# A change to a kernel

A Trainium2 kernel in raw Bass. Each change is traced through the code before it is run; then its result is given, and at the end why.

## The inputs

From the reference program:

~~~python
kernel_name = 'mk_vit_tower_d1_tok_img768_r4_17024e'
~~~

The reference program's inputs, by name, type and shape:

~~~text
x: float32 [16, 3, 96, 96]
L0_tok_ln_weight: float32 [3840]
L0_tok_ln_bias: float32 [3840]
L0_tok_proj_weight: float32 [192, 3840]
L0_tok_proj_bias: float32 [192]
L0_attn_w_qkv: float32 [192, 2304]
L0_attn_scale: float32 [12]
L0_attn_w_out: float32 [768, 192]
L0_attn_b_out: float32 [192]
L0_ffn_Ws: float32 [192, 9]
L0_ffn_bs: float32 [9]
L0_ffn_W1: float32 [9, 192, 768]
L0_ffn_b1: float32 [9, 768]
L0_ffn_W2: float32 [9, 768, 192]
L0_ffn_b2: float32 [9, 192]
~~~

## The kernel

This version passes the check below. Parts that the changes do not touch are left out, as marked.

~~~python
import numpy as np
import concourse.bass as bass
from concourse import mybir
from contextlib import ExitStack
B, C, IMG, PATCH, SIDE = 16, 3, 96, 16, 6
N = SIDE * SIDE
TOK = B * N
D = 192
DH = D // 2
XL = 8
PIX = C * PATCH * 2
HALO = 4 * C * PATCH // XL
ROWS = PIX + HALO
SHIFTS = 5
PATCH_DIM = PATCH * PATCH * C * SHIFTS
HEADS, HD = 12, 64
INNER = HEADS * HD
HP = HEADS // 2
KEEP = int(N * 0.75)
assert N - 1 - KEEP == 8
PAIRS = B // 2
PT = 2 * N
EXP, FF = 9, 768
# ... lines 24 to 30 stand in the diff
def rows(t):
    return min(P, TOK - t * P)
# ... lines 33 to 39 stand in the diff
def constants():
    t = np.zeros((P, CONST_W), np.float32)
    def col(n):
        return t[:, CONST[n][0]:CONST[n][1]]
    col("ident")[:] = np.eye(P)
    col("upper")[:] = np.triu(np.ones((P, P)), 1)
    for p in range(P):
        if p % 64 < N:
            col("diag")[p, p % 64] = -BIG
# ... lines 49 to 57 stand in the diff
    cnt[:, 1:, :] += 1
    cnt[:, :-1, :] += 1
    col("count")[:PIX] = cnt.reshape(PIX, XL)
    col("count")[PIX:ROWS] = 1
    return t
def build(nc, xk, pk, ph, lnw, lnb, pb, wqkv, scale, wout, bout, ws, bs, w1, b1, w2, b2, b1c, consts, out):
    fp32 = mybir.dt.float32
    u32 = mybir.dt.uint32
    i32 = mybir.dt.int32
# ... lines 67 to 74 stand in the diff
        def sem(name):
            return ctx.enter_context(nc.semaphore(name))
        A_W = 2 * EXP * FF + EXP * FM * D
        region = sb("region", [P, A_W])
        at = 0
# ... lines 80 to 86 left out
        pw = take(SHIFTS * XL * D, "p (f s d) -> p f s d", f=SHIFTS, s=XL)
# ... lines 88 to 92 left out
        w1a = region[:, 0:EXP * FF].rearrange("p (e f) -> p e f", e=EXP)
        w1b = region[:, EXP * FF:2 * EXP * FF].rearrange("p (e f) -> p e f", e=EXP)
        w2s = region[:, 2 * EXP * FF:A_W].rearrange("p (e m d) -> p e m d", e=EXP, m=FM)
        cst = sb("cst", [P, CONST_W])
        def const(n, p0=0, p1=P):
            return cst[p0:p1, CONST[n][0]:CONST[n][1]]
        ones = sb("ones", [P, P])
        half = sb("half", [P, 1])
# ... lines 101 to 107 stand in the diff
        b1_s = sb("b1_s", [P, FM])
        scq = sb("scq", [P, HP])
        bias = sb("bias", [P, D])
# ... lines 111 to 124 stand in the diff
        work = sb("work", [P, 6912])
        at = 0
        def take2(width, shape, **kw):
            nonlocal at
            v = work[:, at:at + width].rearrange(shape, **kw)
            at += width
            return v
# ... lines 132 to 137 left out
        mx = take2(HEADS * 8, "p (h n) -> p h n", h=HEADS)
        se = take2(N, "p (h n) -> p h n", h=1)
        rowm = take2(HEADS, "p (h n) -> p h n", h=HEADS)
# ... lines 141 to 155 stand in the diff
        ls = sb("ls", [P, TT, 1])
        pr = sb("pr", [P, TT, 1])
# ... lines 158 to 160 left out
        oh = sb("oh", [P, TT, EXP])
        routed = sb("routed", [P, TT, 1])
# ... lines 163 to 169 stand in the diff
        base = sb("base", [P, 1, 8])
        rb = sb("rb", [P, TT, 8])
        rb2 = sb("rb2", [P, TT, 8])
        slot = sb("slot", [P, TT, 1])
# ... lines 174 to 184 stand in the diff
        lnw_in, cst_in, ph_in, wq_in, wo_in, small_in = (sem(f"{n}_in") for n in (
            "lnw", "cst", "halo_w", "wqkv", "wout", "small"))
        pw_in = [sem(f"pw_in{f}") for f in range(SHIFTS)]
        w1_in, w2_in, wc_in = sem("w1_in"), sem("w2_in"), sem("common_w_in")
        set_up, pads, zeroed = sem("ones_set"), sem("pads_zeroed"), sem("blocks_zeroed")
        xsum_done, sqsum_done = sem("pixel_sums"), sem("square_sums")
        mean_mm, xc_done, sq_done, var_mm, bias_mm, bias_ev = (sem(n) for n in (
            "mean_mm", "centred", "squared", "var_mm", "bias_mm", "bias_ev"))
        fold, first_w, var_ev, rs_done, proj_mm = (sem(n) for n in (
# ... lines 194 to 197 left out
        qk_mm, v_mm, s_mm, t_mm, av_mm = (sem(n) for n in (
            "qk_mm", "v_mm", "s_mm", "pT_mm", "av_mm"))
        qk_ev, v_ev, d_ev, t_ev, o_ev = (sem(n) for n in (
            "qk_ev", "v_ev", "dots_ev", "pT_ev", "oT_ev"))
        top8, dropped, se_sum, se_done, logit, rmax, shifted, expd, summed, invd, probs = (sem(n) for n in (
            "top8", "dropped", "se_sum", "se_done", "logits_ready", "row_max", "shifted", "exp_done",
            "row_sum", "row_inv", "probs_ready"))
        zeros_out = sem("zero_rows_written")
# ... lines 206 to 221 stand in the diff
        block = ctx.enter_context(nc.Block())
        @block.sync
        def _(sp):
            sp.dma_start(cst[:, :], consts).then_inc(cst_in, 16)
            for i in range(4):
                sp.dma_start(xs[0:ROWS, 2 * i:2 * i + 2], xk[:, 2 * i:2 * i + 2]).then_inc(x_in[i], 16)
            sp.dma_start(lnw_s[0:ROWS], lnw).then_inc(lnw_in, 16)
            sp.dma_start(lnb_s[0:ROWS], lnb).then_inc(lnw_in, 16)
            for f in range(SHIFTS):
                sp.dma_start(pw[0:PIX, f], pk[:, f]).then_inc(pw_in[f], 16)
                if f == 0:
                    sp.dma_start(pw[PIX:ROWS, 0], ph).then_inc(ph_in, 16)
            sp.dma_start(rowv[0:1, 0:D], pb).then_inc(small_in, 16)
            sp.dma_start(rowv[0:1, D:2 * D], bout).then_inc(small_in, 16)
            sp.dma_start(rowv[0:1, 3 * D:], bs).then_inc(small_in, 16)
            sp.dma_start(scq[:, :], scale).then_inc(small_in, 16)
            sp.dma_start(ws_s[:, :, :], ws).then_inc(small_in, 16)
            sp.dma_start(b2_s[:, :], b2).then_inc(small_in, 16)
# ... lines 240 to 251 stand in the diff
            sp.dma_start(w2s[:, 0], w2[:, 0]).then_inc(wc_in, 16)
            sp.dma_start(w1a[0:DH, 1:EXP], w1[0:DH, 1:EXP]).then_inc(w1_in, 16)
            sp.dma_start(w1b[0:DH, 1:EXP], w1[DH:D, 1:EXP]).then_inc(w1_in, 16)
# ... lines 255 to 272 stand in the diff
            pe.wait_ge(xsum_done, XL)
            for half_ in range(2):
                nc.tensor.matmul(ps[0:ROWS, half_, 0:288], ones[0:ROWS, 0:ROWS],
# ... lines 276 to 278 left out
            for f in range(SHIFTS):
                pe.wait_ge(pw_in[f], 16)
                if f == 0:
# ... lines 282 to 291 stand in the diff
            def transposes(t, ready, bank):
                pe.wait_ge(hn_done, ready)
                for k in range(2):
                    mm = nc.tensor.transpose(ps[0:DH, bank, k * P:k * P + rows(t)],
                                             hn[0:rows(t), t, k * DH:(k + 1) * DH],
                                             const("ident", 0, rows(t))[:, 0:rows(t)])
                mm.then_inc(hT_mm, 1)
            for t in range(TT):
                if t == 4:
                    pe.wait_ge(h_done, 1)
                for s in range(XL):
                    mm = nc.tensor.matmul(ps[0:rows(t), PROJ_BANK[t], 0:D],
                                          xc[0:ROWS, s, t * P:t * P + rows(t)], weff[0:ROWS, s, :],
                                          start=(s == 0), stop=(s == XL - 1))
                mm.then_inc(proj_mm, 1)
                if t == 0:
                    pe.wait_ge(sqsum_done, XL)
                    for u in range(TT):
                        mm = nc.tensor.matmul(ps[0:rows(u), 3, u:u + 1], sqsum[0:ROWS, 0, u * P:u * P + rows(u)],
# ... lines 311 to 316 stand in the diff
            pe.wait_ge(hT_ev, 2)
            transposes(3, 4, 0)
            pe.wait_ge(wq_in, 16)
            def qk(half_, m):
                for which in range(2):
                    n = (half_ * HP + m) * 2 + which
                    wait(pe, qk_ev, n - 3)
                    for k in range(2):
                        mm = nc.tensor.matmul(ps[:, (2, 3, 0, 1)[n % 4], 0:288],
# ... lines 326 to 329 left out
            def probs_T(s):
                pe.wait_ge(probs, 2 * s + 2)
                for c, bank in enumerate((0, 1, 7)):
                    for g in range(4):
                        mm = nc.tensor.transpose(ps[:, bank, g * P:(g + 1) * P],
# ... lines 335 to 346 left out
            def values(s):
                wait(pe, v_ev, s)
                for c in range(2):
                    for k in range(2):
                        for b in range(2):
                            c0 = s * PT + b * N
                            mm = nc.tensor.matmul(ps[64 * b:64 * b + 64, 2 + c, 0:384], hnT[:, k, c0:c0 + 64],
                                                  wq_s[:, k, 2 * INNER + c * 384:2 * INNER + (c + 1) * 384],
                                                  start=(k == 0), stop=(k == 1))
                mm.then_inc(v_mm, 1)
# ... lines 357 to 380 left out
            pe.wait_ge(qk_ev, 4 * HP)
            dots(2)
            values(0)
            values(1)
            for s in range(3, PAIRS + 1):
# ... lines 386 to 393 stand in the diff
            def out_proj(t):
                pe.wait_ge(o_ev, min(PAIRS, (t * P + rows(t) + PT - 1) // PT))
                wait(pe, h2_done, t - 1)
# ... lines 397 to 426 left out
            for m in range(FM):
# ... lines 428 to 431 left out
                for half_ in range(2):
                    for k, w in enumerate((w1a, w1b)):
                        mm = nc.tensor.matmul(ps[:, m % 2 * 2 + half_, 0:288], w[0:DH, 0, m * P:(m + 1) * P],
                                              xnT[:, k, half_ * 288:half_ * 288 + 288],
# ... lines 436 to 451 stand in the diff
                mm = nc.tensor.transpose(ps[0:EXP, (7 if t < 4 else 5), t % 4 * P:t % 4 * P + P], cmix[:, t, :], const("ident"))
            mm.then_inc(cT_mm, 1)
            pe.wait_ge(c1_ev, FM)
            for t in range(TT):
                if t >= 2:
                    pe.wait_ge(acc_a, t - 1)
                    pe.wait_ge(acc_b, t - 1)
                for m in range(FM):
                    mm = nc.tensor.matmul(ps[0:rows(t), t % 2, 0:D], hcT[:, m, t * P:t * P + rows(t)],
                                          w2s[:, 0, m, :], start=(m == 0), stop=(m == FM - 1))
                mm.then_inc(c2_mm, 1)
                if t == 0:
                    pe.wait_ge(cT_ev, 2)
                nc.tensor.matmul(ps[0:rows(t), 2 + t % 2, 0:D], cT[0:EXP, t, 0:rows(t)], b2_s[:, :],
                                 start=True, stop=True).then_inc(b2_mm, 1)
            pe.wait_ge(texp_done, 1)
# ... lines 468 to 537 stand in the diff
            for s in range(XL):
# ... lines 539 to 548 left out
            for half_ in range(2):
                dve.wait_ge(mean_mm, half_ + 1)
                c0 = half_ * 288
                nc.vector.scalar_tensor_tensor(
# ... lines 553 to 555 left out
                    .then_inc(xc_done, 1)
            dve.wait_ge(first_w, XL)
            for f in range(1, SHIFTS):
# ... lines 559 to 561 left out
                for s in range(XL):
                    c = f * XL + s
                    ins = nc.vector.scalar_tensor_tensor(
# ... lines 565 to 570 stand in the diff
                    nc.vector.tensor_scalar(sqsum[0:ROWS, 0, :], sq[0:ROWS, 0, :], cnt[:, 0:1], None, ALU.mult)\
                        .then_inc(sqsum_done, 1)
                else:
                    dve.wait_ge(sqsum_done, s)
                    nc.vector.scalar_tensor_tensor(out=sqsum[0:ROWS, 0, :], in0=sq[0:ROWS, s, :],
# ... lines 576 to 582 stand in the diff
                                    ALU.mult, ALU.add).then_inc(var_ev, 1)
            dve.wait_ge(rs_done, 2)
            chain = 0
            def norm(t, which, chain):
# ... lines 587 to 589 left out
                nc.vector.bn_aggr(mv[0:n, t, :], st[0:n, t, :]).then_inc(ln_chain, 1)
# ... lines 591 to 593 left out
                return chain + 2
# ... lines 595 to 601 stand in the diff
                n = rows(t)
                dve.wait_ge(proj_mm, t + 1)
                nc.vector.scalar_tensor_tensor(out=h[0:n, t, :], in0=ps[0:n, PROJ_BANK[t], 0:D],
                                               scalar=rs[0:n, t, :], in1=bias[0:n, :], op0=ALU.mult,
                                               op1=ALU.add).then_inc(h_done, 1)
# ... lines 607 to 675 left out
            def link(ins):
                nonlocal n_route
                n_route += 1
                ins.then_inc(route, 1)
                dve.wait_ge(route, n_route)
# ... lines 681 to 685 left out
            nc.vector.tensor_tensor(out=le[:, :, :], in0=lg[:, :, :], in1=lm[:, :, :].broadcast_to([P, TT, EXP]),
                                    op=ALU.subtract).then_inc(lsub, 1)
            for t in range(TT):
                ins = nc.vector.max(out=mx8[:, t, :], in_=lg[:, t, :])
            link(ins)
            for t in range(TT):
                ins = nc.vector.max_index(out=ix8[:, t, :], in_max=mx8[:, t, :], in_values=lg[:, t, :])
            link(ins)
            link(nc.vector.tensor_copy(ixf[:, :, :], ix8[:, :, 0:1]))
            nc.vector.tensor_tensor(out=oh[:, :, :], in0=ixf[:, :, :].broadcast_to([P, TT, EXP]),
# ... lines 696 to 701 stand in the diff
            link(nc.vector.reciprocal(pr[:, :, :], ls[:, :, :]))
            link(nc.vector.tensor_tensor(out=pe_w[:, :, :], in0=pr[:, :, :], in1=routed[:, :, :], op=ALU.mult))
            link(nc.vector.tensor_scalar(ome[:, :, :], pe_w[:, :, :], -1.0, 1.0, ALU.mult, ALU.add))
            nc.vector.tensor_tensor(out=cmix[:, :, 1:EXP], in0=oh[:, :, 1:EXP],
                                    in1=pe_w[:, :, :].broadcast_to([P, TT, EXP - 1]), op=ALU.mult)\
                .then_inc(cm_done, 1)
# ... lines 708 to 714 stand in the diff
            link(nc.vector.tensor_tensor(out=prod[:, :, :],
                                         in0=ntile[:, :, :].rearrange("p e o -> p o e").broadcast_to([P, 8, 8]),
                                         in1=const("tri").rearrange("p (e k) -> p e k", e=8), op=ALU.mult))
# ... lines 718 to 724 stand in the diff
            link(nc.vector.tensor_tensor(out=rb2[:, :, :], in0=rb[:, :, :], in1=oh[:, :, 1:EXP], op=ALU.mult))
# ... lines 726 to 736 stand in the diff
            dve.wait_ge(cT_mm, 1)
# ... lines 738 to 740 left out
            for t in range(TT):
                n = rows(t)
                dve.wait_ge(c2_mm, t + 1)
                nc.vector.scalar_tensor_tensor(out=acc[0:n, t, :], in0=ps[0:n, t % 2, 0:D], scalar=ome[0:n, t, :],
                                               in1=h[0:n, t, :], op0=ALU.mult, op1=ALU.add).then_inc(acc_a, 1)
                dve.wait_ge(b2_mm, t + 1)
# ... lines 747 to 781 stand in the diff
            act.wait_ge(pw_in[0], 16)
# ... lines 783 to 786 left out
            act.wait_ge(xc_done, 2)
            for s in range(XL):
                nc.scalar.activation(sq[0:ROWS, s, :], xc[0:ROWS, s, :], ACT.Square).then_inc(sq_done, 1)
            def hT_out(i, t, bank, to):
                act.wait_ge(hT_mm, i + 1)
                n = rows(t)
                nc.scalar.activation(to[:, :, t * P:t * P + n],
                                     ps[0:DH, bank, 0:2 * P].rearrange("p (k n) -> p k n", k=2)[:, :, 0:n],
                                     ACT.Copy).then_inc(hT_ev, 1)
# ... lines 796 to 848 left out
            act.wait_ge(lsub, 1)
            nc.scalar.activation(le[:, :, :], le[:, :, :], ACT.Exp).then_inc(le_exp, 1)
            for m in range(FM):
                act.wait_ge(c1_mm, m + 1)
# ... lines 853 to 884 stand in the diff
                                    op=ALU.pow).then_inc(rs_done, 1)
            nc.gpsimd.tensor_tensor(out=rs[0:64, 4, :], in0=var[0:64, 4, :], in1=half[0:64, :],
                                    op=ALU.pow).then_inc(rs_done, 1)
            def rstd(i, t):
                pool.wait_ge(ve_done, i + 1)
                n = rows(t)
                nc.gpsimd.tensor_tensor(out=rl[0:n, t, :], in0=ve[0:n, t, :], in1=half[0:n, :],
# ... lines 892 to 898 stand in the diff
                pool.wait_ge(se_done, s + 1)
                wait(pool, probs, 2 * s - 2)
                nc.gpsimd.tensor_tensor(out=rr[par], in0=se.broadcast_to([P, HEADS, N]), in1=rr[par],
                                        op=ALU.subtract).then_inc(logit, 1)
            def normalise(s, par):
                pool.wait_ge(expd, s + 1)
                pool.wait_ge(invd, s + 1)
                pool.wait_ge(logit, min(PAIRS, s + 2) if isinstance(s, int) else s + 2)
# ... lines 907 to 920 left out
            normalise(PAIRS - 1, 1)
# ... lines 922 to 942 stand in the diff
    import concourse.bacc as bacc
# ... lines 944 to 962 left out
        to = ((0, 0), (0, 1), (0, -1), (1, 0), (-1, 0))
# ... lines 964 to 970 left out
        table = np.zeros((ROWS, SHIFTS, XL), body.dtype)
# ... lines 972 to 990 left out
    arrays = {f"{k}_dram": whole(v) for k, v in arrays.items()}
# ... lines 992 to 998 stand in the diff
~~~

## The check

Each version is built for the chip and then run in the instruction-level simulator with its race detector on. The run must end, and the outputs must be finite and agree with the reference within bounds. A version can fail by a data race, a semaphore race, a deadlock, NaN or inf, wrong values, a read of memory that it has not written, or a refusal by the build. The simulator fills memory that was never written with NaN and refuses most reads of bytes that still belong to an earlier tile. The race detector takes semaphore waits and drains, with what follows from them, as order. Queue order serves between TensorE's matmuls and transposes, except in the row-tile case below; on another engine it does not order a compute instruction's write after an earlier compute instruction's read, whatever the distance. It also counts as data races, when nothing orders them, two engines on one PSUM bank and 32-partition quadrant, reads included; two matmuls from different row tiles of one tiling mode into one bank and quadrant; and two Pool instructions in which different Q7 cores both read or both write the same 16 partitions, the cores being counted from each operand's start partition. A wait on an engine's compute instruction covers its earlier compute instructions. Most reads of SBUF or PSUM bytes last written under another tensor's name are refused, padding included.

## Change 1, to the kernel above

~~~diff
--- before.py
+++ after.py
@@ -24,7 +24,12 @@
 FM = FF // 128
 P = 128
 TT = (TOK + P - 1) // P
-SEL = TOK // P + (EXP - 1)
+GS = 64
+GROUPS = (TOK + (EXP - 1) * (GS - 1)) // GS
+TILES = (GROUPS + 1) // 2
+SLOTS = TILES * P
+STEPS = (TOK + GS - 1) // GS
+ROW = D + 2
 BIG = 1e30
 EPS = 1e-5
 PROJ_BANK = (4, 5, 6, 1, 4)
@@ -33,7 +38,7 @@
 CONST = {}
 _at = 0
 for _n, _w in (("ident", P), ("upper", P), ("diag", N), ("diag_out", N), ("tri", 64), ("iota", EXP),
-               ("steps", 40), ("tile", SEL), ("spare", TT), ("count", XL)):
+               ("steps", 8 * STEPS), ("group", 2 * TILES), ("spare", TT), ("token", TT), ("count", XL)):
     CONST[_n] = (_at, _at + _w)
     _at += _w
 CONST_W = _at
@@ -49,9 +54,10 @@
             col("diag_out")[p, N - 1 - p % 64] = -3 * BIG
     col("tri")[:] = np.tril(np.ones((8, 8))).reshape(-1)
     col("iota")[:] = np.arange(EXP)
-    col("steps")[:] = np.tile(np.arange(5) * P, 8)
-    col("tile")[:] = np.arange(SEL)
-    col("spare")[:] = SEL * P + np.arange(P)[:, None] + P * np.arange(TT)
+    col("steps")[:] = np.tile(np.arange(STEPS) * GS, 8)
+    col("group")[:] = np.arange(2 * TILES)
+    col("token")[:] = np.arange(P)[:, None] + P * np.arange(TT)
+    col("spare")[:] = SLOTS + col("token")
     cnt = np.ones((C, PATCH, PATCH))
     cnt[:, :, 1:] += 1
     cnt[:, :, :-1] += 1
@@ -67,8 +73,8 @@
     ALU = mybir.AluOpType
     ACT = mybir.ActivationFunctionType
     AX = mybir.AxisListType
-    xg_dram = nc.dram_tensor("xg_scratch", (SEL * P + TT * P, D), fp32).ap()
-    yg_dram = nc.dram_tensor("yg_scratch", (SEL * P, D), fp32).ap()
+    xg_dram = nc.dram_tensor("xg_scratch", (SLOTS + TT * P, ROW), fp32).ap()
+    acc_dram = nc.dram_tensor("acc_scratch", (TOK + 1, D), fp32).ap()
     with ExitStack() as ctx:
         def sb(name, shape, dt=fp32):
             return ctx.enter_context(nc.sbuf_tensor(name, shape, dt))
@@ -101,7 +107,8 @@
         lnw_s = sb("lnw_s", [P, SHIFTS * XL])
         lnb_s = sb("lnb_s", [P, SHIFTS * XL])
         rowv = sb("rowv", [1, 3 * D + EXP])
-        wq_s = sb("wq_s", [DH, 2, 3 * INNER])
+        wq_all = sb("wq_s", [P, 6 * INNER])
+        wq_s = wq_all[0:DH, :].rearrange("p (k n) -> p k n", k=2)
         wo_s = sb("wo_s", [P, HP, D])
         ws_s = sb("ws_s", [DH, 2, EXP])
         b2_s = sb("b2_s", [EXP, D])
@@ -111,14 +118,14 @@
         var = sb("var", [P, TT, 1])
         rs = sb("rs", [P, TT, 1])
         h = sb("h", [P, TT, D])
-        hn = sb("hn", [P, TT, D])
+        hn = sb("hn", [P, TT, ROW])
         st = sb("st", [P, TT, 6])
         mv = sb("mv", [P, TT, 2])
         ve = sb("ve", [P, TT, 1])
         rl = sb("rl", [P, TT, 1])
         hnT = sb("hnT", [DH, 2, TOK + 64])
         xnT = hnT
-        qT = sb("qT", [P, HP, TOK + 64])
+        qT = sb("qT", [P, HP, TOK + 64])[:, :, :]
         kT = sb("kT", [P, HP, TOK])
         oT = kT
         hcT = oT[:, :, :]
@@ -141,15 +148,22 @@
         sums = take2(HEADS, "p (h n) -> p h n", h=HEADS)
         inv = take2(HEADS, "p (h n) -> p h n", h=HEADS)
         pblk = [sb(f"pblk{i}", [P, HEADS, P]) for i in range(2)]
+        assert at <= 5000
+        thirty2 = work[:, 5800:5800 + P]
+        bias4 = work[:, 6000:6000 + D]
+        empty = work[:, 5000:5000 + SLOTS // 2 // P * ROW].rearrange("p (a d) -> p a d", d=ROW)
         at = 0
         xg = [take2(D, "p (a d) -> p a d", a=1) for _ in range(2)]
         xT = [take2(2 * P, "p (k n) -> p k n", k=2) for _ in range(2)]
         hs = [take2(FF, "p (m n) -> p m n", m=FM) for _ in range(2)]
         hT = [take2(FF, "p (m n) -> p m n", m=FM) for _ in range(2)]
         ys = [take2(D, "p (a d) -> p a d", a=1) for _ in range(2)]
+        ag = [take2(D, "p (a d) -> p a d", a=1) for _ in range(2)]
         acc = take2(TT * D, "p (t d) -> p t d", t=TT)
-        yg = take2(TT * D, "p (t d) -> p t d", t=TT)
         cT = take2(TT * P, "p (t n) -> p t n", t=TT)
+        wb1 = [wq_all[:, i * 2 * FF:(i + 1) * 2 * FF].rearrange("p (k f) -> p k f", k=2) for i in range(2)]
+        qflat = qT.rearrange("p m n -> p (m n)")
+        wb2 = [qflat[:, i * FM * D:(i + 1) * FM * D].rearrange("p (m d) -> p m d", m=FM) for i in range(2)]
         lg = sb("lg", [P, TT, EXP])
         le = sb("le", [P, TT, EXP])
         lm = sb("lm", [P, TT, 1])
@@ -163,7 +177,8 @@
         pe_w = sb("pe_w", [P, TT, 1])
         ome = sb("ome", [P, TT, 1])
         cmix = sb("cmix", [P, TT, EXP])
-        over = sb("over", [P, 8, 5])
+        over = sb("over", [P, 8, STEPS])
+        pf = sb("pf", [P, TT + 1, 8])
         ntile = sb("ntile", [P, 8, 1])
         prod = sb("prod", [P, 8, 8])
         cum = sb("cum", [P, 8, 1])
@@ -174,11 +189,12 @@
         spare = sb("spare", [P, TT, 1])
         slot_s = sb("slot_s", [P, TT, 1])
         idx_s = sb("idx_s", [P, TT], u32)
-        idx_g = sb("idx_g", [P, TT], u32)
-        tge = sb("tge", [1, SEL, 8])
-        tex = sb("tex", [1, SEL, 1])
-        tex2 = sb("tex2", [1, SEL, 1])
-        texi = sb("texi", [1, SEL], i32)
+        tge = sb("tge", [1, 2 * TILES, 8])
+        tex = sb("tex", [1, 2 * TILES, 1])
+        tex2 = sb("tex2", [1, 2 * TILES, 1])
+        texi = sb("texi", [1, 2 * TILES], i32)
+        meta = sb("meta", [P, TILES, 2])
+        row_i = sb("row_i", [P, TILES], u32)
         nsum = sb("nsum", [P, 8, 1])
         ps = ctx.enter_context(nc.psum_tensor("ps", [P, 8, 512], fp32))
         x_in = [sem(f"x_in{i}") for i in range(4)]
@@ -206,16 +222,18 @@
         om_mm, h2_done, lg_mm, lg_ev, le_exp, route, oh_done, rank_mm, cm_done, cT_mm, cT_ev = (
             sem(n) for n in ("out_mm", "h2_done", "router_mm", "router_ev", "router_exp", "route",
                              "onehot", "rank_mm", "mix_done", "mixT_mm", "mixT_ev"))
-        sexp_in, lsub, dispatch, slots_done, texp_done, scattered = (sem(n) for n in (
-            "sexp_in", "lsub", "dispatch", "slots_done", "tile_expert", "scattered"))
+        lsub, slots_done, pf_done, texp_done, scattered = (sem(n) for n in (
+            "logits_less_max", "slots_done", "earlier_tokens", "tile_expert", "scattered"))
         c1_mm, c1_ev, c2_mm, b2_mm, acc_a, acc_b = (sem(n) for n in (
             "common1_mm", "common1_ev", "common2_mm", "b2_mm", "acc_a", "acc_b"))
         xg_in = [sem(f"xg_in{i}") for i in range(2)]
-        ys_out = [sem(f"ys_out{i}") for i in range(2)]
         xT_mm, xT_ev, f1_mm, f1_ev, f2T_mm, f2T_ev, f2_mm, y_ev = (sem(n) for n in (
             "xT_mm", "xT_ev", "up_mm", "gelu_done", "hT_mm", "hT_ev2", "down_mm", "y_ev"))
-        yg_in = [sem(f"yg_in{t}") for t in range(TT)]
-        fin, stored = sem("final"), sem("stored")
+        meta_in, rows_ready, stored, rows_out = (sem(n) for n in (
+            "meta_in", "row_numbers", "common_stored", "rows_out"))
+        ag_in = [sem(f"common_in{i}") for i in range(2)]
+        empty_set, wb1_ready, wb2_ready, bias4_mm, bias4_ev = (sem(n) for n in (
+            "empty_set", "second_up_weights", "second_down_weights", "bias4_mm", "bias4_ev"))
         def wait(eng, s, n):
             if not isinstance(n, int) or n > 0:
                 eng.wait_ge(s, n)
@@ -240,12 +258,12 @@
             sp.dma_start(b1_s[:, :], b1c).then_inc(small_in, 16)
             sp.dma_start(wq_s[:, :, :], wqkv).then_inc(wq_in, 16)
             sp.dma_start(wo_s[:, :, :], wout).then_inc(wo_in, 16)
-            sp.wait_ge(zeroed, 2)
-            zero = pblk[0][:, :, :].rearrange("p h n -> p (h n)")[:, 0:SEL // 2 * D]
+            sp.wait_ge(empty_set, 2)
             for i in range(2):
-                half_rows = SEL * P // 2
-                sp.dma_start(xg_dram[i * half_rows:(i + 1) * half_rows, :]
-                             .rearrange("(p a) d -> p (a d)", p=P), zero).then_inc(zeros_out, 16)
+                sp.dma_start(xg_dram[i * SLOTS // 2:(i + 1) * SLOTS // 2, :]
+                             .rearrange("(p a) d -> p (a d)", p=P), empty.rearrange("p a d -> p (a d)"))\
+                    .then_inc(zeros_out, 16)
+            sp.dma_start(acc_dram[TOK:TOK + 1, :], empty[0:1, 0, 0:D]).then_inc(zeros_out, 16)
             sp.wait_ge(proj_mm, TT)
             sp.dma_start(w1a[0:DH, 0], w1[0:DH, 0]).then_inc(wc_in, 16)
             sp.dma_start(w1b[0:DH, 0], w1[DH:D, 0]).then_inc(wc_in, 16)
@@ -255,18 +273,20 @@
             sp.dma_start(w1b[DH:DH + 1, :], b1).then_inc(w1_in, 16)
             sp.dma_start(w2s[:, 1:EXP], w2[:, 1:EXP]).then_inc(w2_in, 16)
             sp.wait_ge(scattered, 16 * TT)
-            def load_tile(s, par):
+            def load_tile(s):
                 wait(sp, xT_mm, s - 1)
-                sp.dma_start(xg[par][:, 0, :], xg_dram[bass.ds(s * P, P), :]).then_inc(xg_in[par], 16)
-            load_tile(0, 0)
-            load_tile(1, 1)
-            with sp.Fori(1, SEL // 2) as i:
-                for par in range(2):
-                    load_tile(2 * i + par, par)
-            for t in range(TT):
-                sp.wait_ge(fin, t + 1)
-                sp.dma_start(out[t * P:t * P + rows(t), :], acc[0:rows(t), t, :]).then_inc(stored, 16)
-            sp.wait_ge(stored, 16 * TT)
+                sp.dma_start(xg[s % 2][:, 0, :], xg_dram[s * P:(s + 1) * P, 0:D]).then_inc(xg_in[s % 2], 16)
+            load_tile(0)
+            load_tile(1)
+            sp.dma_start(meta[:, :, :], xg_dram[0:SLOTS, D:ROW].rearrange("(t p) c -> p t c", p=P))\
+                .then_inc(meta_in, 16)
+            for t in range(TT):
+                sp.wait_ge(acc_b, t + 1)
+                for to in (acc_dram, out):
+                    sp.dma_start(to[t * P:t * P + rows(t), :], acc[0:rows(t), t, :]).then_inc(stored, 16)
+            for s in range(2, TILES):
+                load_tile(s)
+            sp.wait_ge(rows_out, 16 * TILES)
         @block.tensor
         def _(pe):
             pe.wait_ge(set_up, 2)
@@ -282,10 +302,17 @@
                     pe.wait_ge(ph_in, 16)
                 n = ROWS if f == 0 else PIX
                 for s in range(XL):
-                    nc.tensor.matmul(ps[:, 2, 0:D], lnb_s[0:n, f * XL + s:f * XL + s + 1].broadcast_to([n, P]),
-                                     pw[0:n, f, s, :], start=(f == 0 and s == 0), stop=False)
+                    o = 32 * (s % 4)
+                    mm = nc.tensor.matmul(ps[o:o + 32, 2, 0:D],
+                                          lnb_s[0:n, f * XL + s:f * XL + s + 1].broadcast_to([n, 32]),
+                                          pw[0:n, f, s, :], start=(f == 0 and s < 4),
+                                          stop=(f == SHIFTS - 1 and s >= 4))
+            mm.then_inc(bias4_mm, 1)
             pe.wait_ge(small_in, 16 * 7)
-            nc.tensor.matmul(ps[:, 2, 0:D], ones[0:1, :], rowv[0:1, 0:D], start=False, stop=True)\
+            pe.wait_ge(bias4_ev, 1)
+            pe.wait_ge(xc_done, 2)
+            nc.tensor.matmul(ps[:, 0, 0:D], ones[0:1, :], rowv[0:1, 0:D], start=True, stop=False)
+            nc.tensor.matmul(ps[:, 0, 0:D], thirty2[:, :], bias4[:, :], start=False, stop=True)\
                 .then_inc(bias_mm, 1)
             pe.wait_ge(xc_done, 2)
             pe.wait_ge(fold, SHIFTS - 1)
@@ -311,6 +338,8 @@
                                               ones[0:ROWS, 0:1], start=True, stop=True)
                     mm.then_inc(var_mm, 1)
                 if t >= 2:
+                    if t == 2:
+                        pe.wait_ge(bias_ev, 1)
                     if t == 4:
                         pe.wait_ge(hT_ev, 1)
                     transposes(t - 2, t - 1, (7, 0)[t % 2])
@@ -386,8 +415,8 @@
                 if s < PAIRS:
                     dots(s)
                 probs_T(s - 3)
+                values(s - 1)
                 av(s - 3)
-                values(s - 1)
             probs_T(PAIRS - 2)
             av(PAIRS - 2)
             pe.wait_ge(wo_in, 16)
@@ -436,16 +465,12 @@
                                               start=(k == 0), stop=(k == 1))
                 mm.then_inc(c1_mm, 1)
                 if m == 3:
-                    pe.wait_ge(oh_done, 1)
-                    for t in range(TT):
-                        nc.tensor.matmul(ps[:, 6, t * 8:t * 8 + 8], const("upper"), oh[:, t, 1:EXP],
-                                         start=True, stop=(t == 0))
-                        for u in range(t):
-                            nc.tensor.matmul(ps[:, 6, t * 8:t * 8 + 8], ones[:, :], oh[:, u, 1:EXP],
-                                             start=False, stop=(u == t - 1))
-                    for u in range(TT):
-                        mm = nc.tensor.matmul(ps[:, 6, TT * 8:TT * 8 + 8], ones[:, :], oh[:, u, 1:EXP],
-                                              start=(u == 0), stop=(u == TT - 1))
+                    pe.wait_ge(pf_done, TT)
+                    for to, table, rhs, first, last in (
+                            (ps[:, 6, 0:TT * 8], const("upper"), oh[:, :, 1:EXP], True, False),
+                            (ps[:, 6, 0:TT * 8], ones[:, :], pf[:, 0:TT, :], False, True),
+                            (ps[:, 6, TT * 8:TT * 8 + 8], ones[:, :], pf[:, TT, :], True, True)):
+                        mm = nc.tensor.matmul(to, table, rhs, start=first, stop=last)
                     mm.then_inc(rank_mm, 1)
             pe.wait_ge(cm_done, 2)
             for t in range(TT):
@@ -468,70 +493,67 @@
             pe.wait_ge(w1_in, 48)
             pe.wait_ge(w2_in, 16)
             pe.wait_ge(acc_b, TT)
-            def tile_T(s, par):
-                pe.wait_ge(xg_in[par], (s // 2 + 1) * 16 if isinstance(s, int) else (s - par) * 8 + 16)
+            def tile_T(s):
+                par = s % 2
+                pe.wait_ge(xg_in[par], 16 * (s // 2 + 1))
                 wait(pe, xT_ev, s - 1)
                 for k in range(2):
                     mm = nc.tensor.transpose(ps[0:DH, (4, 7)[par], k * P:(k + 1) * P],
                                              xg[par][:, 0, k * DH:(k + 1) * DH], const("ident"))
                 mm.then_inc(xT_mm, 1)
-            def up(s, par):
-                e = pe.value_load(texi[0:1, bass.ds(s, 1)], min_val=1, max_val=EXP - 1)
+            def up(s):
+                par = s % 2
+                e = pe.value_load(texi[0:1, 2 * s:2 * s + 1], min_val=1, max_val=EXP - 1)
                 pe.wait_ge(xT_ev, s + 1)
+                pe.wait_ge(wb1_ready, s + 1)
                 wait(pe, f1_ev, s)
                 for c in range(2):
-                    nc.tensor.matmul(ps[:, c, 0:384], xT[par][0:DH, 0, :],
-                                     w1a[0:DH, bass.ds(e, 1), c * 384:(c + 1) * 384], start=True, stop=False)
-                    mm = nc.tensor.matmul(ps[:, c, 0:384], xT[par][0:DH + 1, 1, :],
-                                          w1b[0:DH + 1, bass.ds(e, 1), c * 384:(c + 1) * 384],
-                                          start=False, stop=True)
+                    cols = slice(c * 384, (c + 1) * 384)
+                    for k, (n, w) in enumerate(((DH, w1a), (DH + 1, w1b))):
+                        nc.tensor.matmul(ps[0:GS, c, 0:384], xT[par][0:n, k, 0:GS],
+                                         w[0:n, bass.ds(e, 1), cols], start=(k == 0), stop=(k == 1))
+                        mm = nc.tensor.matmul(ps[GS:P, c, 0:384], xT[par][0:n, k, GS:P],
+                                              wb1[par][0:n, k, cols], start=(k == 0), stop=(k == 1))
                 mm.then_inc(f1_mm, 1)
-            def hidden_T(s, par):
+            def hidden_T(s):
                 pe.wait_ge(f1_ev, s + 1)
                 wait(pe, f2T_ev, s)
                 for m in range(FM):
-                    mm = nc.tensor.transpose(ps[:, 2 + m // 3, m % 3 * P:(m % 3 + 1) * P], hs[par][:, m, :],
+                    mm = nc.tensor.transpose(ps[:, 2 + m // 3, m % 3 * P:(m % 3 + 1) * P], hs[s % 2][:, m, :],
                                              const("ident"))
                 mm.then_inc(f2T_mm, 1)
-            def down(s, par):
-                e = pe.value_load(texi[0:1, bass.ds(s, 1)], min_val=1, max_val=EXP - 1)
+            def down(s):
+                par = s % 2
+                e = pe.value_load(texi[0:1, 2 * s:2 * s + 1], min_val=1, max_val=EXP - 1)
                 pe.wait_ge(f2T_ev, s + 1)
+                pe.wait_ge(wb2_ready, s + 1)
                 wait(pe, y_ev, s - 1)
                 for m in range(FM):
-                    mm = nc.tensor.matmul(ps[:, 5 + par, 0:D], hT[par][:, m, :], w2s[:, bass.ds(e, 1), m, :],
+                    nc.tensor.matmul(ps[0:GS, 5 + par, 0:D], hT[par][:, m, 0:GS], w2s[:, bass.ds(e, 1), m, :],
+                                     start=(m == 0), stop=(m == FM - 1))
+                    mm = nc.tensor.matmul(ps[GS:P, 5 + par, 0:D], hT[par][:, m, GS:P], wb2[par][:, m, :],
                                           start=(m == 0), stop=(m == FM - 1))
                 mm.then_inc(f2_mm, 1)
-            def step(s, par):
-                up(s + 1, 1 - par)
-                tile_T(s + 2, par)
-                down(s - 1, 1 - par)
-                hidden_T(s, par)
-            tile_T(0, 0)
-            up(0, 0)
-            tile_T(1, 1)
-            up(1, 1)
-            tile_T(2, 0)
-            hidden_T(0, 0)
-            step(1, 1)
-            step(2, 0)
-            with pe.Fori(1, (SEL - 4) // 2) as i:
-                step(2 * i + 1, 1)
-                step(2 * i + 2, 0)
-            s = SEL - 3
-            step(s, 1)
-            s = SEL - 2
-            up(s + 1, 1)
-            down(s - 1, 1)
-            hidden_T(s, 0)
-            down(s, 0)
-            hidden_T(s + 1, 1)
-            down(s + 1, 1)
+            tile_T(0)
+            tile_T(1)
+            up(0)
+            for s in range(TILES):
+                if s + 1 < TILES:
+                    up(s + 1)
+                if s + 2 < TILES:
+                    tile_T(s + 2)
+                if s >= 1:
+                    down(s - 1)
+                hidden_T(s)
+            down(TILES - 1)
         @block.vector
         def _(dve):
             nc.vector.memset(ones[:, :], 1.0).then_inc(set_up, 1)
             nc.vector.memset(half[:, :], -0.5).then_inc(set_up, 1)
+            nc.vector.memset(thirty2[:, :], 1 / 32)
             nc.vector.memset(hnT[:, :, TOK:], 0.0)
             nc.vector.memset(qT[:, :, TOK:], 0.0)
+            nc.vector.memset(pf[:, 0, :], 0.0)
             nc.vector.memset(lg[:, :, :], 0.0).then_inc(pads, 1)
             cnt = const("count", 0, ROWS)
             dve.wait_ge(cst_in, 16)
@@ -565,6 +587,8 @@
                         out=weff[0:PIX, s, :], in0=pw[0:PIX, f, s, :], scalar=lnw_s[0:PIX, c:c + 1],
                         in1=weff[0:PIX, s, :], op0=ALU.mult, op1=ALU.add)
                 ins.then_inc(fold, 1)
+            dve.wait_ge(bias4_mm, 1)
+            nc.vector.tensor_copy(bias4[:, :], ps[:, 2, 0:D]).then_inc(bias4_ev, 1)
             for s in range(XL):
                 dve.wait_ge(sq_done, s + 1)
                 if s == 0:
@@ -576,7 +600,7 @@
                                                    scalar=cnt[:, s:s + 1], in1=sqsum[0:ROWS, 0, :],
                                                    op0=ALU.mult, op1=ALU.add).then_inc(sqsum_done, 1)
             dve.wait_ge(bias_mm, 1)
-            nc.vector.tensor_copy(bias[:, :], ps[:, 2, 0:D]).then_inc(bias_ev, 1)
+            nc.vector.tensor_copy(bias[:, :], ps[:, 0, 0:D]).then_inc(bias_ev, 1)
             dve.wait_ge(var_mm, 1)
             nc.vector.tensor_scalar(var[:, 0:4, 0], ps[:, 3, 0:4], 1.0 / PATCH_DIM, EPS, ALU.mult, ALU.add)
             nc.vector.tensor_scalar(var[0:64, 4:5, 0], ps[0:64, 3, 4:5], 1.0 / PATCH_DIM, EPS,
@@ -595,7 +619,7 @@
             def normed(t, which):
                 n = rows(t)
                 dve.wait_ge(rl_done, which * TT + t + 1)
-                nc.vector.tensor_scalar(hn[0:n, t, :], h[0:n, t, :], mv[0:n, t, 0:1], rl[0:n, t, :],
+                nc.vector.tensor_scalar(hn[0:n, t, 0:D], h[0:n, t, :], mv[0:n, t, 0:1], rl[0:n, t, :],
                                         ALU.subtract, ALU.mult).then_inc(hn_done, 1)
             dve.wait_ge(bias_ev, 1)
             for t in range(TT):
@@ -696,6 +720,11 @@
                                     in1=const("iota").unsqueeze(1).broadcast_to([P, TT, EXP]),
                                     op=ALU.is_equal).then_inc(oh_done, 1)
             dve.wait_ge(oh_done, 1)
+            nc.vector.tensor_copy(pf[:, 1, :], oh[:, 0, 1:EXP]).then_inc(pf_done, 1)
+            for t in range(1, TT):
+                dve.wait_ge(pf_done, t)
+                nc.vector.tensor_tensor(out=pf[:, t + 1, :], in0=pf[:, t, :], in1=oh[:, t, 1:EXP], op=ALU.add)\
+                    .then_inc(pf_done, 1)
             nc.vector.tensor_scalar(routed[:, :, :], oh[:, :, 0:1], -1.0, 1.0, ALU.mult, ALU.add)
             dve.wait_ge(le_exp, 1)
             link(nc.vector.tensor_reduce(ls[:, :, :], le[:, :, :], axis=AX.X, op=ALU.add))
@@ -708,7 +737,7 @@
             nc.vector.tensor_copy(cmix[:, :, 0:1], ome[:, :, :]).then_inc(cm_done, 1)
             dve.wait_ge(rank_mm, 1)
             link(nc.vector.tensor_copy(nsum[:, :, 0], ps[:, 6, TT * 8:TT * 8 + 8]))
-            link(nc.vector.tensor_tensor(out=over[:, :, :], in0=nsum[:, :, :].broadcast_to([P, 8, 5]),
+            link(nc.vector.tensor_tensor(out=over[:, :, :], in0=nsum[:, :, :].broadcast_to([P, 8, STEPS]),
                                          in1=const("steps").rearrange("p (e k) -> p e k", e=8),
                                          op=ALU.is_gt))
             link(nc.vector.tensor_reduce(ntile[:, :, :], over[:, :, :], axis=AX.X, op=ALU.add))
@@ -718,7 +747,7 @@
             link(nc.vector.tensor_reduce(cum[:, :, :], prod[:, :, :], axis=AX.X, op=ALU.add))
             link(nc.vector.tensor_tensor(out=base[:, 0, :], in0=cum[:, :, 0], in1=ntile[:, :, 0],
                                          op=ALU.subtract))
-            link(nc.vector.tensor_scalar(base[:, 0, :], base[:, 0, :], float(P), None, ALU.mult))
+            link(nc.vector.tensor_scalar(base[:, 0, :], base[:, 0, :], float(GS), None, ALU.mult))
             link(nc.vector.tensor_tensor(out=rb[:, :, :],
                                          in0=ps[:, 6, 0:TT * 8].rearrange("p (t e) -> p t e", e=8),
                                          in1=base[:, :, :].broadcast_to([P, TT, 8]), op=ALU.add))
@@ -726,11 +755,12 @@
             nc.vector.tensor_tensor(out=spare[:, :, 0], in0=oh[:, :, 0], in1=const("spare"), op=ALU.mult)
             link(nc.vector.tensor_reduce(slot[:, :, :], rb2[:, :, :], axis=AX.X, op=ALU.add))
             link(nc.vector.tensor_tensor(out=slot_s[:, :, :], in0=slot[:, :, :], in1=spare[:, :, :], op=ALU.add))
-            nc.vector.tensor_copy(idx_s[:, :], slot_s[:, :, 0])
-            nc.vector.tensor_copy(idx_g[:, :], slot[:, :, 0]).then_inc(slots_done, 1)
+            nc.vector.tensor_copy(hn[:, :, D], pr[:, :, 0]).then_inc(slots_done, 1)
+            nc.vector.tensor_copy(hn[:, :, D + 1], const("token")).then_inc(slots_done, 1)
+            nc.vector.tensor_copy(idx_s[:, :], slot_s[:, :, 0]).then_inc(slots_done, 1)
             link(nc.vector.tensor_tensor(
-                out=tge[:, :, :], in0=const("tile", 0, 1).unsqueeze(2).broadcast_to([1, SEL, 8]),
-                in1=cum[0:1, :, :].rearrange("p e o -> p o e").broadcast_to([1, SEL, 8]), op=ALU.is_ge))
+                out=tge[:, :, :], in0=const("group", 0, 1).unsqueeze(2).broadcast_to([1, 2 * TILES, 8]),
+                in1=cum[0:1, :, :].rearrange("p e o -> p o e").broadcast_to([1, 2 * TILES, 8]), op=ALU.is_ge))
             link(nc.vector.tensor_reduce(tex[:, :, :], tge[:, :, :], axis=AX.X, op=ALU.add))
             link(nc.vector.tensor_scalar(tex2[:, :, :], tex[:, :, :], float(EXP - 2), 1.0, ALU.min, ALU.add))
             nc.vector.tensor_copy(texi[:, :], tex2[:, :, 0]).then_inc(texp_done, 1)
@@ -747,35 +777,54 @@
                 dve.wait_ge(acc_a, t + 1)
                 nc.vector.tensor_tensor(out=acc[0:n, t, :], in0=ps[0:n, 2 + t % 2, 0:D], in1=acc[0:n, t, :],
                                         op=ALU.add).then_inc(acc_b, 1)
-            def xT_out(s, par):
+            def second_up(s):
+                e = dve.value_load(texi[0:1, 2 * s + 1:2 * s + 2], min_val=1, max_val=EXP - 1)
+                wait(dve, f1_mm, s - 1)
+                for k, (n, w) in enumerate(((DH, w1a), (DH + 1, w1b))):
+                    ins = nc.vector.tensor_copy(wb1[s % 2][0:n, k, :], w[0:n, bass.ds(e, 1), :])
+                ins.then_inc(wb1_ready, 1)
+            def second_down(s):
+                e = dve.value_load(texi[0:1, 2 * s + 1:2 * s + 2], min_val=1, max_val=EXP - 1)
+                wait(dve, f2_mm, s - 1)
+                nc.vector.tensor_copy(wb2[s % 2], w2s[:, bass.ds(e, 1), :, :]).then_inc(wb2_ready, 1)
+            def xT_out(s):
                 dve.wait_ge(xT_mm, s + 1)
                 wait(dve, f1_mm, s - 1)
-                nc.vector.tensor_copy(xT[par][0:DH], ps[0:DH, (4, 7)[par], 0:2 * P]
+                nc.vector.tensor_copy(xT[s % 2][0:DH], ps[0:DH, (4, 7)[s % 2], 0:2 * P]
                                       .rearrange("p (k n) -> p k n", k=2)).then_inc(xT_ev, 1)
-            def hT_out(s, par):
+            def hT_out(s):
                 dve.wait_ge(f2T_mm, s + 1)
                 wait(dve, f2_mm, s - 1)
-                nc.vector.tensor_copy(hT[par].rearrange("p (c m) n -> p c (m n)", c=2), ps[:, 2:4, 0:384])\
+                nc.vector.tensor_copy(hT[s % 2].rearrange("p (c m) n -> p c (m n)", c=2), ps[:, 2:4, 0:384])\
                     .then_inc(f2T_ev, 1)
-            for s in range(3):
-                xT_out(s, s % 2)
-            hT_out(0, 0)
-            for s in (1, 2):
-                xT_out(s + 2, s % 2)
-                hT_out(s, s % 2)
-            with dve.Fori(1, (SEL - 4) // 2) as i:
-                for j, par in ((1, 1), (2, 0)):
-                    xT_out(2 * i + j + 2, par)
-                    hT_out(2 * i + j, par)
-            xT_out(SEL - 1, 1)
-            hT_out(SEL - 3, 1)
-            hT_out(SEL - 2, 0)
-            hT_out(SEL - 1, 1)
-            for t in range(TT):
-                n = rows(t)
-                dve.wait_ge(yg_in[t], 16)
-                nc.vector.scalar_tensor_tensor(out=acc[0:n, t, :], in0=yg[0:n, t, :], scalar=pe_w[0:n, t, :],
-                                               in1=acc[0:n, t, :], op0=ALU.mult, op1=ALU.add).then_inc(fin, 1)
+            def y_out(s):
+                par = s % 2
+                dve.wait_ge(f2_mm, s + 1)
+                dve.wait_ge(ag_in[par], 16 * (s // 2 + 1))
+                wait(dve, rows_out, 16 * (s - 1))
+                nc.vector.scalar_tensor_tensor(out=ys[par][:, 0, :], in0=ps[:, 5 + par, 0:D],
+                                               scalar=meta[:, s, 0:1], in1=ag[par][:, 0, :], op0=ALU.mult,
+                                               op1=ALU.add).then_inc(y_ev, 1)
+            dve.wait_ge(texp_done, 1)
+            dve.wait_ge(w1_in, 48)
+            dve.wait_ge(w2_in, 16)
+            for s in range(2):
+                second_up(s)
+                second_down(s)
+            dve.wait_ge(meta_in, 16)
+            nc.vector.tensor_copy(row_i[:, :], meta[:, :, 1]).then_inc(rows_ready, 1)
+            xT_out(0)
+            xT_out(1)
+            for s in range(TILES):
+                if s + 2 < TILES:
+                    second_up(s + 2)
+                    xT_out(s + 2)
+                if s >= 1:
+                    y_out(s - 1)
+                hT_out(s)
+                if 1 <= s < TILES - 1:
+                    second_down(s + 1)
+            y_out(TILES - 1)
         @block.scalar
         def _(act):
             act.wait_ge(lnw_in, 32)
@@ -853,32 +902,19 @@
                 nc.scalar.activation(hcT[:, m, :].rearrange("p (a n) -> p a n", a=2),
                                      ps[:, m % 2 * 2:m % 2 * 2 + 2, 0:288], ACT.Gelu,
                                      bias=b1_s[:, m:m + 1]).then_inc(c1_ev, 1)
-            def gelu(s, par):
+            for s in range(TILES):
                 act.wait_ge(f1_mm, s + 1)
                 wait(act, f2T_mm, s - 1)
-                nc.scalar.activation(hs[par].rearrange("p (c m) n -> p c (m n)", c=2), ps[:, 0:2, 0:384],
+                nc.scalar.activation(hs[s % 2].rearrange("p (c m) n -> p c (m n)", c=2), ps[:, 0:2, 0:384],
                                      ACT.Gelu).then_inc(f1_ev, 1)
-            def y_store(s, par):
-                act.wait_ge(f2_mm, s + 1)
-                wait(act, ys_out[par], (s // 2) * 16 if isinstance(s, int) else (s - par) * 8)
-                nc.scalar.activation(ys[par][:, 0, :], ps[:, 5 + par, 0:D], ACT.Copy).then_inc(y_ev, 1)
-                act.wait_ge(y_ev, s + 1)
-                act.dma_start(yg_dram[bass.ds(s * P, P), :], ys[par][:, 0, :]).then_inc(ys_out[par], 16)
-            gelu(0, 0)
-            gelu(1, 1)
-            for s in range(2, 4):
-                gelu(s, s % 2)
-                y_store(s - 2, s % 2)
-            with act.Fori(2, SEL // 2) as i:
-                for par in range(2):
-                    gelu(2 * i + par, par)
-                    y_store(2 * i + par - 2, par)
-            y_store(SEL - 2, 0)
-            y_store(SEL - 1, 1)
         @block.gpsimd
         def _(pool):
             for i in range(2):
                 nc.gpsimd.memset(pblk[i][:, :, :], 0.0).then_inc(zeroed, 1)
+            pool.wait_ge(zeroed, 2)
+            nc.gpsimd.memset(empty[:, :, :], 0.0).then_inc(empty_set, 1)
+            pool.wait_ge(empty_set, 1)
+            nc.gpsimd.memset(empty[:, :, D + 1:ROW], float(TOK)).then_inc(empty_set, 1)
             pool.wait_ge(set_up, 2)
             pool.wait_ge(var_ev, 1)
             nc.gpsimd.tensor_tensor(out=rs[:, 0:4, 0], in0=var[:, 0:4, 0], in1=half[:, :].broadcast_to([P, 4]),
@@ -892,7 +928,7 @@
                                         op=ALU.pow).then_inc(rl_done, 1)
             for t in range(TT):
                 rstd(t, t)
-            pool.wait_ge(zeros_out, 32)
+            pool.wait_ge(zeros_out, 48)
             pool.wait_ge(cst_in, 16)
             def logits(s, par):
                 pool.wait_ge(dropped, s + 1)
@@ -922,21 +958,30 @@
             pool.wait_ge(probs, 2 * PAIRS)
             for t in range(TT):
                 rstd(TT + t, t)
-            pool.wait_ge(slots_done, 1)
+            pool.wait_ge(slots_done, 3)
             pool.wait_ge(hn_done, 2 * TT)
             for t in range(TT):
                 n = rows(t)
                 nc.gpsimd.indirect_dma_start(
                     out=xg_dram, out_offset=bass.IndirectOffsetOnAxis(ap=idx_s[0:n, t:t + 1], axis=0),
                     in_=hn[0:n, t, :], in_offset=None).then_inc(scattered, 16)
-            for par in range(2):
-                pool.wait_ge(ys_out[par], 16 * SEL // 2)
-            for t in range(TT):
-                n = rows(t)
+            pool.wait_ge(rows_ready, 1)
+            pool.wait_ge(stored, 32 * TT)
+            def common_rows(s):
+                wait(pool, y_ev, s - 1)
                 nc.gpsimd.indirect_dma_start(
-                    out=yg[0:n, t, :], out_offset=None, in_=yg_dram,
-                    in_offset=bass.IndirectOffsetOnAxis(ap=idx_g[0:n, t:t + 1], axis=0))\
-                    .then_inc(yg_in[t], 16)
+                    out=ag[s % 2][:, 0, :], out_offset=None, in_=acc_dram,
+                    in_offset=bass.IndirectOffsetOnAxis(ap=row_i[:, s:s + 1], axis=0)).then_inc(ag_in[s % 2], 16)
+            common_rows(0)
+            common_rows(1)
+            for s in range(TILES):
+                pool.wait_ge(y_ev, s + 1)
+                wait(pool, rows_out, 16 * s)
+                nc.gpsimd.indirect_dma_start(
+                    out=out, out_offset=bass.IndirectOffsetOnAxis(ap=row_i[:, s:s + 1], axis=0),
+                    in_=ys[s % 2][:, 0, :], in_offset=None).then_inc(rows_out, 16)
+                if s + 2 < TILES:
+                    common_rows(s + 2)
 def kernel(x, L0_tok_ln_weight, L0_tok_ln_bias, L0_tok_proj_weight, L0_tok_proj_bias, L0_attn_w_qkv,
            L0_attn_scale, L0_attn_w_out, L0_attn_b_out, L0_ffn_Ws, L0_ffn_bs, L0_ffn_W1, L0_ffn_b1,
            L0_ffn_W2, L0_ffn_b2):
@@ -992,7 +1037,7 @@
     nc = bacc.Bacc("TRN2", target_bir_lowering=False, num_devices=1)
     args = [nc.dram_tensor(k, v.shape, mybir.dt.from_np(v.dtype), kind="ExternalInput").ap()
             for k, v in arrays.items()]
-    out = nc.dram_tensor("out_dram", (TOK, D), mybir.dt.float32, kind="ExternalOutput").ap()
+    out = nc.dram_tensor("out_dram", (TOK + 1, D), mybir.dt.float32, kind="ExternalOutput").ap()
     build(nc, *args, out)
     r = run_bass_kernel_spmd(nc, [arrays], core_ids=[0])
-    return r.results[0]["out_dram"].reshape(B, N, D)
+    return r.results[0]["out_dram"][:TOK].reshape(B, N, D)
~~~

### Trace

1. The diff in order.
- Sizes: GS=64, GROUPS=(576+504)//64=16, TILES=8, SLOTS=1024, STEPS=9, ROW=194. "steps" is 72 wide, "group" 16, "token" 5.
- DRAM: `xg_dram` (1664,194), `acc_dram` (577,192), `out` 577 rows.
- SBUF: `wq_all`, wider `hn`, views `thirty2`, `bias4`, `empty`, `ag` in `work`; `wb1` in `wq_all`, `wb2` in `qT`; new `pf`, `meta`, `row_i`.
- Semaphores: `yg_in`, `ys_out`, `fin` and `dispatch` go; `pf_done`, `meta_in`, `rows_out`, `ag_in`, `wb1_ready`, `wb2_ready`, `bias4_*` and `empty_set` come.
- SP: empty rows, `meta` load, two stores of `acc`, unrolled loads.
- PE: bias in four column tiles of bank 2, then bank 0; `values` before `av`; rank from `pf`; tiles of two 64-row groups.
- DVE: weight copies, `y_out`. ACT: GELU only. Pool: gathers from `acc_dram`, scatters to `out`.

2. Space, added up because it is tight. In floats per partition: region 24192, cst 507, ones and half 129, lnw/lnb 80, rowv 585, wq_all 4608, wo 1152, ws 18, b2 192, b1/scq/bias 204, var/rs 10, h 960, hn 970, st/mv/ve/rl 50, hnT 1280, qT 3840, kT 3456, work 6912, pblk 3072. These come to 52217. The router tensors add about 811, taking `mx8`, `ix8`, `ixf` (declarations left out) as 40, 40 and 5. The total is 53028 floats, or 212112 bytes. The Trainium skill (SBUF) gives 224−16 KiB, or about 208 KiB. That leaves about 700 bytes; rounding each tensor to 32 bytes costs 400 more, leaving about 300. It fits on that basis, thinly; a 64-byte rounding would not.

3. `work`. The assertion bounds the first layout at 5000. `empty` covers 5000 to 5776 (4·194), `thirty2` 5800 to 5928, `bias4` 6000 to 6192. Second layout: xg 384, xT 896, hs 2432, hT 3968, ys 4352, ag 4736, acc 5696, cT 6336, under 6912. Can `acc` overwrite `empty` while the zero DMAs read it? Pool's `pool.wait_ge(zeros_out, 48)` counts all three DMAs and precedes attention, on which the `acc` writes depend. `cT` follows `cT_mm`, later on PE than the reads of `thirty2` and `bias4`. The two overlapping Pool memsets are split by `pool.wait_ge(empty_set, 1)`.

4. Bias. Slice s goes to partitions 32·(s%4). The starts at f=0, s<4 clear four different quadrants, so no group clears another's bits (PSUM page of the Trainium skill). All use row start 0, so these are column tiles, not different row tiles. DVE copies all 128 partitions after `bias4_mm`. A 1/32 matrix sums 32 equal rows of each of four partial sums, which is the old sum. Bank 0 held a mean; `pe.wait_ge(xc_done, 2)` covers its reads. Its next writer, `transposes` at t=3, follows the `bias_ev` wait at t==2. DVE reaches `bias4_mm` after `fold`, and PE needs nothing later from DVE before then, so there is no cycle.

5. `values(s - 1)` before `av(s - 3)`. Could the v evacuation have relied on `av(s-3)` preceding `v_mm`? Evacuation of v(s−1) may reuse the buffer of s−3. The evacuating lines and `av` are left out, so an explicit `av_mm` wait cannot be confirmed. The printed side holds: `wait(pe, v_ev, s)` protects banks 2 and 3, and needs only the evacuation of the previous values. This place stays open.

6. Routing. `pf[:,0]` is zero and `pf[:,t+1]=pf[:,t]+oh[:,t]`, each step behind `dve.wait_ge(pf_done, t)`; increments are 1+4=5=TT. Upper·oh plus ones·pf gives the old rank; the third matmul's start clears bits only after the first group has ended. With nine steps, ceil(n/64) reaches 9. At most 16 groups give slots below 1024. `texi` is clamped to 1..8.

7. Rows. Pool waits `slots_done` 3 and `hn_done` 2·TT, then scatters 194-wide rows. Zeroing is complete first. Empty slots keep gate 0 and token 576, so they gather the zero row 576 of `acc_dram` and write `out` row 576, which the host cuts off. Repeated indices in one scatter let only one write land (DMA page of the Trainium skill), but every value is zero and that row is dropped.

8. SP. Tiles 0 and 1 and `meta` are loaded after 80 on `scattered`. Then 2·5 stores raise `stored` to 160, the value Pool awaits. Load 2 waits `xT_mm` 1. No wait before the stores needs Pool's gathers.

9. Expert loop by hand.
- Start: DVE copies weights 0 and 1 after `texp_done`, `w1_in` 48 and `w2_in` 16, so value loads and reads are covered. `wq_all` and `qT` were last read by PE before the `c2_mm` and `b2_mm` DVE waited on. Row 96 of `wb1` is written by the 97-row copy.
- s=0: PE up(1) needs `xT_ev` 2, `wb1_ready` 2, `f1_ev` 1; tile_T(2) needs load 2; hidden_T(0). DVE second_up(2) needs `f1_mm` 1, then xT_out(2), hT_out(0).
- s=3: PE up(4), tile_T(5), down(2) with `wb2_ready` 3 (DVE trip 1) and `y_ev` 1, hidden_T(3). DVE second_up(5) at `f1_mm` 4, y_out(2) at `f2_mm` 3 and `rows_out` 16, second_down(4) at `f2_mm` 3.
- s=7: PE down(6), hidden_T(7), down(7) with `wb2_ready` 8, from DVE trip 6. DVE y_out(6), hT_out(7), y_out(7). The chain always advances.

10. PSUM in the loop. up writes banks 0 and 1 after `f1_ev` s; each half is a 64-column tile in its own quadrants. Banks 4/7 wait `xT_ev` s−1, banks 5/6 `y_ev` s−1, banks 2/3 `f2T_ev` s. `y_out` has one PSUM tensor input.

11. Output. Scatter s waits `y_ev` s+1 and `rows_out` 16·s, so scatters never overlap. `ys` reuse waits 16·(s−1). `ag` reuse waits `y_ev`, and each `ag_in` has one gather in flight. SP ends on 128. Values: acc holds ome·common + h + mixed b2; the gate pr multiplies y without b2. That is the old sum.

12. Operand forms. The copies take `w[0:n, bass.ds(e, 1), :]` into a 2-D view, and the rank matmul a 3-D moving operand into a 2-D output. Element counts agree (768 and 40). The Trainium skill does not say whether the builder compares ranks; the matmuls with `bass.ds(e, 1)` already mix them.

13. Weighing. No printed line shows a fault. Open are the margin of about 300 bytes, operand rank and the hidden v evacuation. The riskiest new access is the row scatter into `out` over SP's stores, closed by `pool.wait_ge(stored, 32 * TT)`. The forecast is that it passes.

Verdict before the run: it passes the check (chance of passing: 73 in 100).

### Result

The version passed the check.

## Why change 1 passed

A near version failed with a data race:

~~~text
RaceCondition: Single-core race (core 0)
WRITE(out_dram) without proper synchronization with prior op WRITE(out_dram) that updates rows_out to 16, but this WRITE only waited on rows_out >= 0. Both are SDMA packets (numbered per (queue, engine) ring, over the whole run, in the order their producers registered them): prior is packets on SWDGE queue 0 (qPoolDynamic) engines 0,1,2,3,4,5,6,7 (#7 on engine 0); current is packets on SWDGE queue 0 (qPoolDynamic) engines 0,1,2,3,4,5,6,7,8,9,10,11,12,13,14,15 (#9 on engine 0): the two DMAs spray these bytes over their engines differently (or the simulator does not know which engine moves which [cut]
[cut]
~~~

From that version to this one:

~~~diff
--- before.py
+++ after.py
@@ -977,4 +977,5 @@
             for s in range(TILES):
                 pool.wait_ge(y_ev, s + 1)
+                wait(pool, rows_out, 16 * s)
                 nc.gpsimd.indirect_dma_start(
                     out=out, out_offset=bass.IndirectOffsetOnAxis(ap=row_i[:, s:s + 1], axis=0),
~~~

The likeliest break is the row scatter. Each trip writes `out` at `row_i[:, s:s + 1]`, and every empty slot carries token `TOK` (576), set by `float(TOK)` in `empty`. There are 1024 slots and 576 tokens, so at least 448 slots are empty. At 128 rows a tile they span four tiles or more, and several scatters write row 576. Issue order on Pool's queue gives no order: the Trainium skill's DMA page says two DMAs on one queue are not ordered, and that the full semaphore count is.

`wait(pool, rows_out, 16 * s)` supplies that count: scatter 1 waits for 16, scatter 7 for 112. `y_ev` covers the producer of `ys` and, through `wait(dve, rows_out, 16 * (s - 1))` in `y_out`, reaches no further than scatter s−2; without the new line, scatter s−1 stays unordered before scatter s.

The near version lacks that one line. Its message blames a write to `out_dram` that "only waited on rows_out >= 0" after a prior one that "updates rows_out to 16": scatter 0 and, likely, scatter 1. That the shared bytes are row 576 is likely too; the visible message names no row. The raced data would be zeros in a row that `[:TOK]` cuts off.

The deciding rule comes from that page, and the message applies it. The pass itself is a simulator result; a chip run is not run.

The trace in hindsight. Step 11 decided it: "Scatter s waits `y_ev` s+1 and `rows_out` 16·s, so scatters never overlap" closes the pair that the near version's message blames. Step 7 had the reason for the overlap, row 576, but only within one scatter; step 13 ranked the scatter against SP's stores instead. Recounted: 212112 bytes, 400 of rounding, semaphore values 80, 160 and 128. Step 2 guessed the sizes of `mx8`, `ix8` and `ixf`, and step 5 rested on the left-out v evacuation. The pass settles for the build and simulator the space, the operand ranks and the v order; it settles none of them for a chip.

To carry over. When a change scatters tiles through an index list with a shared dummy row, check that each scatter waits for the previous one's full semaphore count: the same Pool queue does not order two DMAs' writes of the same row.
